# A change to a kernel

A Trainium2 kernel in Tile for eight cores. Each change is traced through the code before it is run; then its result is given, and at the end why.

## The inputs

From the reference program:

~~~python
kernel_name = 'mk_recurrent_d1_jaxref_r8_177ea9'
~~~

The reference program's inputs, by name, type and shape, before any split over the cores:

~~~text
L0_attn_x: bfloat16 [8, 256, 128]
L0_attn_W_u: bfloat16 [128, 128]
L0_attn_b_u: bfloat16 [128]
L0_attn_W_g: bfloat16 [128, 128]
L0_attn_b_g: bfloat16 [128]
L0_attn_A: bfloat16 [128, 128]
L0_attn_Bm: bfloat16 [128, 128]
L0_attn_Cm: bfloat16 [128, 128]
L0_attn_D: bfloat16 [128]
L0_ffn_Wqkv: bfloat16 [6, 128, 3072]
L0_ffn_q_scale: bfloat16 [6, 64]
L0_ffn_k_scale: bfloat16 [6, 64]
L0_ffn_Wo: bfloat16 [6, 1024, 128]
L0_ffn_ln_g: bfloat16 [6, 128]
L0_ffn_ln_b: bfloat16 [6, 128]
L0_ffn_W1: bfloat16 [6, 128, 682]
L0_ffn_b1: bfloat16 [6, 682]
L0_ffn_W2: bfloat16 [6, 341, 128]
L0_ffn_b2: bfloat16 [6, 128]
~~~

## The kernel

This version passes the check below.

~~~python
import numpy as np
import ml_dtypes
import concourse.bass as bass
import concourse.tile as tile
from concourse import mybir
BF = mybir.dt.bfloat16
F32 = mybir.dt.float32
ALU = mybir.AluOpType
AF = mybir.ActivationFunctionType
AX = mybir.AxisListType
DEPTH = 6
HEADS = 16
DH = 64
INNER = 1024
DI = 341
T = 256
NEG = -1.0e30
NCST = 736 + 1024
LSC = 30
def input_shard_spec():
    return {"L0_attn_x": (("core_a", "core_b", "hbm"), None, None)}
def _constants():
    bf = ml_dtypes.bfloat16
    half = np.arange(0, DH, 2, dtype=np.float64)
    inv_freq = 1.0 / 10000.0 ** (half / DH)
    t = np.arange(T, dtype=np.float64)
    ang = inv_freq[:, None] * t[None, :]
    base = (half + 0.4 * DH) / (1.4 * DH)
    power = (t - T // 2) / 16.0
    sc = base[:, None] ** power[None, :]
    cos, sin = np.cos(ang), np.sin(ang)
    rep = lambda m: np.tile(m, (4, 1))
    tab = np.concatenate([rep(cos * sc), rep(sin * sc), rep(cos / sc), rep(sin / sc)], axis=1)
    eye = np.eye(128)
    cmat = eye - 1.0 / 128
    onesm = np.full((128, 128), 1.0 / 128)
    j = np.arange(128)[:, None]
    i = np.arange(128)[None, :]
    mask = ((i < j) | (i > j + 32)).astype(np.float64)
    i2 = 128 + np.arange(32)[None, :]
    maskp = ((i2 < j) | (i2 > j + 32)).astype(np.float64)
    selT = np.zeros((128, 2, 4, 4, 32))
    sel = np.zeros((128, 2, 32))
    for w in range(2):
        for m in range(16):
            sel[32 * (m % 4):32 * (m % 4) + 32, w, 16 * w + m] = 1.0
        for g in range(4):
            for hh in range(4):
                selT[32 * g + 16 * w + hh, w, g, hh, :] = 1.0
    c = np.concatenate([eye, cmat, onesm, sel.reshape(128, 64), mask, maskp, NEG * eye, selT.reshape(128, 1024)], axis=1)
    nsel = np.zeros((16, 16, 128))
    for hd in range(16):
        nsel[hd, hd, :] = -1.0
    return c.astype(bf), tab.astype(bf), nsel.reshape(16, 2048).astype(bf)
BIAS = {}
FILL = 10.0
FILL0 = 99.0
ENG = {}
_E = mybir.EngineType
MAN = {_E.Activation, _E.PE, _E.DVE, _E.Pool}
RZ = 1e30
DELTA = 0.15
LAT = 0.15
PELAT = 0.2
class Sched:
    def __init__(self):
        self.tasks = []
        self.last = {}
        self.readers = {}
        self.users = {}
        self.nalloc = {}
    def add(self, eng, *a, r=(), w=(), alloc=None, nb=1, aset=None, tag=None):
        opts, fn = (eng if isinstance(eng, dict) else None), a[-1]
        if opts:
            eng = ENG.get(tag, next(iter(opts)))
            dur = opts[eng]
        else:
            dur = a[0]
        t = len(self.tasks)
        pre = set()
        for k in r:
            if k in self.last:
                pre.add(self.last[k])
        if alloc is None:
            alloc = []
        elif isinstance(alloc, str):
            alloc = [alloc]
        for a in alloc:
            self.users[a] = []
        for k in r:
            if k in self.users or k[:2] == "x.":
                pre.update(self.readers.get(k, ()))
        for k in w:
            if k in self.last:
                pre.add(self.last[k])
            pre.update(self.readers.get(k, ()))
        pre.discard(t)
        for k in r:
            self.readers.setdefault(k, []).append(t)
        for k in w:
            self.last[k] = t
            self.readers[k] = []
        for a in alloc:
            self.nalloc[a] = nb
        for k in set(r) | set(w):
            if k in self.users:
                self.users[k].append(t)
        self.tasks.append(dict(eng=eng, dur=dur, fn=fn, pre=pre, alloc=alloc, aset=aset, tag=tag, opts=opts, keys=set(r) | set(w)))
    def run(self, t0, set0, bias):
        T_ = self.tasks
        n = len(T_)
        succ = [[] for _ in range(n)]
        for i, t in enumerate(T_):
            for p in t["pre"]:
                succ[p].append(i)
        rank = [0.0] * n
        for i in range(n - 1, -1, -1):
            rank[i] = T_[i]["dur"] + LAT + max((rank[s] for s in succ[i]), default=0.0)
        pri = [rank[i] + bias.get(T_[i]["tag"], 0.0) for i in range(n)]
        free = dict(t0)
        bfree = [0.0] * 6
        busy = [False] * 6
        where = {}
        left = {k: len(u) for k, u in self.users.items()}
        fin = {}
        npre = [len(t["pre"]) for t in T_]
        cand = {e: [] for e in free}
        for i in range(n):
            if npre[i] == 0:
                cand[T_[i]["eng"]].append((i, 0.0))
        cur = set0
        order = []
        def slots(nb, taken=()):
            best = None
            for b in range(6):
                if not busy[b] and b not in taken:
                    if best is None or bfree[b] < best[0]:
                        best = (bfree[b], (b,))
            return best
        done = 0
        cols = {}
        while done < n:
            done += 1
            best = None
            for e, cs in cand.items():
                lst = []
                for i, est in cs:
                    t = T_[i]
                    ok, taken = True, ()
                    for a in t["alloc"]:
                        s = slots(self.nalloc[a], taken)
                        if s is None:
                            ok = False
                            break
                        taken += s[1]
                        est = max(est, s[0])
                    if not ok:
                        continue
                    st = max(est, free[e])
                    cost = 1.3 if (t["aset"] and t["aset"] != cur) else 0.0
                    lst.append((st, cost, i))
                if not lst:
                    continue
                m = min(x[0] for x in lst)
                pick = max((x for x in lst if x[0] <= m + DELTA), key=lambda x: pri[x[2]] - 2.0 * x[1])
                if best is None or pick[0] < best[0]:
                    best = (pick[0], pick[1], pick[2], e)
            assert best is not None, "schedule deadlock"
            st, cost, i, e = best
            t = T_[i]
            for a in t["alloc"]:
                s = slots(self.nalloc[a])
                where[a] = s[1]
                for b in s[1]:
                    busy[b] = True
            if t["aset"]:
                cur = t["aset"]
            end = st + cost + t["dur"]
            if e == "PE":
                k = int((st + 8.0) / 3.413)
                if cols.get(k - 1, 0.0) < 1.57:
                    end = st + t["dur"] * 1.6
                cols[k] = cols.get(k, 0.0) + t["dur"]
            if e == "PE" and st - free[e] > FILL0:
                idle = [b for b in range(6) if not busy[b] and b not in [q for a in t["alloc"] for q in where[a]]
                        and bfree[b] + 0.3 < free[e]]
                if idle:
                    order.append((free[e], -1 - min(idle, key=lambda b: bfree[b]), int((st - free[e] - FILL0) * FILL) + 1))
            free[e] = end
            fin[i] = end
            cand[e] = [c for c in cand[e] if c[0] != i]
            for k in t["keys"]:
                if k in left:
                    left[k] -= 1
                    if left[k] == 0:
                        for b in where[k]:
                            busy[b] = False
                            bfree[b] = max(end, max(fin[u] for u in self.users[k])) + LAT
            for s in succ[i]:
                npre[s] -= 1
                if npre[s] == 0:
                    lat = max(fin[p] + (0.02 if T_[p]["eng"] == T_[s]["eng"] else PELAT if T_[p]["eng"] == "PE" else LAT)
                              for p in T_[s]["pre"])
                    cand[T_[s]["eng"]].append((s, lat))
            order.append((st, i, end))
        self.makespan = max(fin.values())
        return order, where
def kernel(tc, ins, outs):
    nc = tc.nc
    V, A, G, PE = nc.vector, nc.scalar, nc.gpsimd, nc.tensor
    out = outs[0]
    cst_np, tab_np, nsel_np = _constants()
    cst_d = nc.inline_tensor(cst_np, name="k_cst")
    nsel_d = nc.inline_tensor(nsel_np, name="k_nsel")
    tab_d = nc.inline_tensor(tab_np, name="k_tab")
    with (
        tc.sbuf_pool(name="w", bufs=1) as wp,
        tc.sbuf_pool(name="wk", bufs=2) as wk,
        tc.psum_pool(name="res", bufs=1) as pres,
        tc.psum_pool(name="banks", bufs=1) as pb_,
    ):
        banks = [pb_.tile([128, 512], F32, name=f"bank{k}") for k in range(6)]
        def bank(b):
            return banks[b][:]
        def small():
            return bank(5)
        x = ins["L0_attn_x"]
        xin = wp.tile([128, 2, 128], BF, name="xin")
        nc.sync.dma_start(xin[:], x[0, :, :].rearrange("(u p) d -> p u d", p=128))
        ct = [wp.tile([128, 448], BF, name="cst0"), wp.tile([128, 288], BF, name="cst1")]
        selT_t = wp.tile([128, 1024], BF, name="cst2")
        nc.sync.dma_start(ct[0][:], cst_d[:, 0:448])
        ident, cmat, onesm = (ct[0][:, 128 * k:128 * k + 128] for k in range(3))
        sel = ct[0][:, 384:448].rearrange("p (w m) -> p w m", w=2)
        mask, maskp, negi = ct[1][:, 0:128], ct[1][:, 128:160], ct[1][:, 160:288]
        selT = selT_t[:].rearrange("p (w g m) -> p w g m", w=2, g=4)
        prow = wp.tile([DEPTH, 384], BF, name="prow")
        nc.gpsimd.dma_start(prow[:, 256:320], ins["L0_ffn_q_scale"][:, :])
        nc.gpsimd.dma_start(prow[:, 320:384], ins["L0_ffn_k_scale"][:, :])
        nc.gpsimd.dma_start(prow[:, 0:128], ins["L0_ffn_ln_g"][:, :])
        nc.gpsimd.dma_start(prow[:, 128:256], ins["L0_ffn_ln_b"][:, :])
        tab = wp.tile([128, 4, T], BF, name="tab")
        b1r = wp.tile([DEPTH, 725], BF, name="b1r")
        b2r = wp.tile([DEPTH, 128], BF, name="b2r")
        srow = wp.tile([3, 128], BF, name="srow")
        V.memset(b1r[:], 0.0)
        kc = wp.tile([128, 3], F32, name="kc")
        V.memset(kc[:, 0:1], 1e-5)
        V.memset(kc[:, 1:2], 0.5 * LSC * float(np.log(2.0)))
        V.memset(kc[:, 2:3], 2.0 ** -62)
        epsc, lsc, tiny = kc[:, 0:1], kc[:, 1:2], kc[:, 2:3]
        wqk, wv_, wo, w1, w2 = [], [], [], [], []
        ssm = wp.tile([128, 5, 128], BF, name="ssm")
        for l in range(DEPTH):
            a = wp.tile([128, 2, 2, 16, 32], BF, name=f"wqk{l}")
            if l == 0:
                raw = wp.tile([128, 2, 1024], BF, name="wraw")
                for w in range(2):
                    nc.sync.dma_start(raw[:, w], ins["L0_ffn_Wqkv"][l, :, w * 1024:(w + 1) * 1024])
                nc.sync.dma_start(tab[:], tab_d[:, :].rearrange("p (k t) -> p k t", k=4))
                nc.sync.dma_start(selT_t[:], cst_d[:, 736:NCST])
                nc.sync.dma_start(ct[1][:], cst_d[:, 448:736])
            else:
                for w in range(2):
                    sw = ins["L0_ffn_Wqkv"][l, :, w * 1024:(w + 1) * 1024].rearrange("p (h a d) -> p h a d", h=16, a=2)
                    for ab in range(2):
                        nc.sync.dma_start(a[:, w, ab], sw[:, :, ab, :])
            wqk.append(a)
            v = wp.tile([128, 1024], BF, name=f"wv{l}")
            nc.sync.dma_start(v[:], ins["L0_ffn_Wqkv"][l, :, 2048:3072])
            wv_.append(v)
            if l == 0:
                nc.gpsimd.dma_start(b1r[:, 0:2 * DI], ins["L0_ffn_b1"][:, :])
                nc.gpsimd.dma_start(b2r[:], ins["L0_ffn_b2"][:, :])
                for k, nm in enumerate(("L0_attn_b_u", "L0_attn_b_g", "L0_attn_D")):
                    nc.gpsimd.dma_start(srow[k:k + 1, :], ins[nm][:].unsqueeze(0))
            b = wp.tile([128, 8, 128], BF, name=f"wo{l}")
            nc.sync.dma_start(b[:], ins["L0_ffn_Wo"][l, :, :].rearrange("(c p) d -> p c d", p=128))
            wo.append(b)
            c1 = wp.tile([128, 2 * DI], BF, name=f"w1{l}")
            nc.sync.dma_start(c1[:], ins["L0_ffn_W1"][l, :, :])
            w1.append(c1)
            c2 = wp.tile([128, 3, 128], BF, name=f"w2{l}")
            nc.sync.dma_start(c2[:, 0:2, :], ins["L0_ffn_W2"][l, 0:256, :].rearrange("(c p) d -> p c d", p=128))
            nc.sync.dma_start(c2[0:85, 2, :], ins["L0_ffn_W2"][l, 256:341, :])
            w2.append(c2)
            if l == 0:
                for k, nm in enumerate(("L0_attn_W_u", "L0_attn_W_g", "L0_attn_A", "L0_attn_Bm", "L0_attn_Cm")):
                    nc.sync.dma_start(ssm[:, k, :], ins[nm][:, :])
        nsel = wp.tile([16, 16, 128], BF, name="nsel")
        nc.sync.dma_start(nsel[:], nsel_d[:, :].rearrange("p (h m) -> p h m", h=16))
        hbuf = []
        for k in range(4):
            hb = wp.tile([128, T], BF, name=f"hb{k}")
            V.memset(hb[64:128, 0:1], 0.0)
            hbuf.append(hb)
        xpu = [pres.tile([128, 128], F32, name=f"xps{u}") for u in range(2)]
        yres = wp.tile([128, 2, 128], BF, name="yres")
        xnT = wp.tile([128, T], BF, name="xnT")
        qbd = wp.tile([128, 2, 4, 4, 32], BF, name="qbd")
        G.memset(qbd[:], 0.0)
        for w in range(2):
            src_w = raw[:, w].rearrange("p (h a d) -> p a h d", h=16, a=2)
            if w == 0:
                V.tensor_copy(wqk[0][:, w], src_w)
            else:
                A.activation(wqk[0][:, w], src_w, AF.Copy)
        eye = wp.tile([128, 128], F32, name="eye")
        V.tensor_copy(eye[:], ident)
        cols = wp.tile([128, 6, DEPTH], F32, name="cols")
        lnb = wp.tile([128, DEPTH], BF, name="lnb")
        scol = wp.tile([128, 3], F32, name="scol")
        qk4 = wp.tile([DEPTH, 4, 4, 32], BF, name="qk4")
        def columns():
            V.tensor_copy(qk4[:], prow[:, 256:384].rearrange("p (s d) -> p s d", s=4).unsqueeze(2).to_broadcast([DEPTH, 4, 4, 32]))
            pr = bank(5)
            for k in range(2):
                PE.matmul(pr[:, 6 * k:6 * k + 6], prow[:, 128 * k:128 * k + 128], ident[0:6, 0:6],
                          start=True, stop=True, skip_group_check=True)
            for k in range(4):
                PE.matmul(pr[:, 12 + 6 * k:18 + 6 * k], qk4[:, k].rearrange("p r d -> p (r d)"), ident[0:6, 0:6],
                          start=True, stop=True, skip_group_check=True)
            V.tensor_copy(cols[:].rearrange("p k l -> p (k l)"), pr[:, 0:36])
            V.tensor_copy(lnb[:], cols[:, 1, :])
        ESET = "natural_log_exp_and_others"
        GSET = "gelu_and_others"
        cur = [None]
        def need(s):
            if cur[0] != s:
                A.preload_act_table_set(s)
                cur[0] = s
        def write_h(hb, u):
            s = 128 * u
            n = 128 if u == 0 else 127
            V.tensor_copy(hb[0:64, s:s + 128], xpu[u][0:64, :])
            V.tensor_copy(hb[64:128, s + 1:s + 1 + n], xpu[u][64:128, 0:n])
        need(ESET)
        xnu = []
        for u in range(2):
            st = wk.tile([128, 6], F32, name="st")
            V.bn_stats(st[:], xin[:, u, :])
            mv = wk.tile([128, 2], F32, name="mv")
            V.bn_aggr(mv[:], st[:])
            rs = wk.tile([128, 1], F32, name="rs")
            A.activation(rs[:], mv[:, 1:2], AF.Ln, bias=epsc)
            A.activation(rs[:], rs[:], AF.Exp, scale=-0.5)
            xn = wp.tile([128, 128], F32, name=f"xn{u}")
            xnu.append(xn)
            V.tensor_scalar(xn[:], xin[:, u, :], mv[:, 0:1], rs[:, 0:1], ALU.subtract, ALU.mult)
            PE.matmul(xpu[u][:], xn[:], eye[:], start=True, stop=True, skip_group_check=True)
            write_h(hbuf[0], u)
        columns()
        for u in range(2):
            V.tensor_copy(xnT[:, 128 * u:128 * u + 128], xpu[u][:])
        y1 = wp.tile([128, T], F32, name="y1")
        S = Sched()
        P = {}
        def add(*a, **k):
            S.add(*a, **k)
        def ps(key, n=512):
            return bank(P[key][0])
        def copy(en, o, i):
            if en == "ACT":
                A.activation(o, i, AF.Copy)
            else:
                (V if en == "DVE" else G).tensor_copy(o, i)
        def tt(en, o, a, b, op):
            (V if en == "DVE" else G).tensor_tensor(o, a, b, op)
        def ssm_branch():
            z = 0.3
            sT = wp.tile([128, 5, 128], BF, name="ssmT")
            wuT, wgT, aT, bT, cT = (sT[:, k, :] for k in range(5))
            am = ssm[:, 2, :]
            gu = wk.tile([128, T], BF, name="gu", bufs=1)
            hbg = wp.tile([128, 1], F32, name="hbg")
            tg = wk.tile([128, T], BF, name="tg", bufs=1)
            sg = wk.tile([128, T], BF, name="sg", bufs=1)
            uT = wk.tile([128, T], BF, name="uT", bufs=1)
            s32 = wp.tile([128, T], F32, name="s32")
            def f():
                p = ps("sp")
                PE.matmul(p[:, 0:3], srow[:], ident[0:3, 0:3], start=True, stop=True)
            add("PE", .1, f, w=["sp"], alloc="sp")
            add("DVE", .1, lambda: V.tensor_copy(scol[:], ps("sp")[:, 0:3]), r=["sp"], w=["scol"])
            def f():
                p = ps("stt").bitcast(BF)[:, 0:640].rearrange("p (k t) -> p k t", k=5)
                for k in range(5):
                    PE.transpose(p[:, k, :], ssm[:, k, :], ident)
            add("PE", .5, f, w=["stt"], alloc="stt")
            add("DVE", .4, lambda: V.tensor_copy(sT[:], ps("stt").bitcast(BF)[:, 0:640].rearrange("p (k t) -> p k t", k=5)),
                r=["stt"], w=["sT"])
            def f():
                pu = ps("pu")
                PE.matmul(pu[:, 0:T], wuT, xnT[:], start=True, stop=True)
                PE.matmul(pu[:, T:2 * T], wgT, xnT[:], start=True, stop=True)
            add("PE", .25, f, r=["sT"], w=["pu"], alloc="pu")
            add("DVE", .1, lambda: V.tensor_scalar(hbg[:], scol[:, 1:2], 0.5, None, ALU.mult), r=["scol"], w=["hbg"])
            def f():
                A.activation(gu[:], ps("pu")[:, 0:T], AF.Gelu, bias=scol[:, 0:1])
                A.activation(tg[:], ps("pu")[:, T:2 * T], AF.Tanh, bias=hbg[:, 0:1], scale=0.5)
            add("ACT", .6, f, r=["pu", "hbg", "scol"], w=["gt"], aset=GSET)
            def f():
                V.tensor_scalar(sg[:], tg[:], 0.5, 0.5, ALU.mult, ALU.add)
                V.tensor_tensor(uT[:], gu[:], sg[:], ALU.mult)
            add("DVE", .35, f, r=["gt"], w=["uT"])
            add("PE", .15, lambda: PE.matmul(ps("pub")[:, 0:T], bT, uT[:], start=True, stop=True), r=["uT"], w=["pub"],
                alloc="pub")
            add("DVE", .35, lambda: V.tensor_copy(s32[:], ps("pub")[:, 0:T]), r=["pub"], w=["s32"])
            m = 1
            a1, q1 = am, aT
            for lev in range(4):
                sb = wk.tile([128, T], BF, name=f"sb{lev}", bufs=1)
                aq2 = wk.tile([128, 256], BF, name=f"aq2{lev}", bufs=1)
                aq3 = wk.tile([128, 384], BF, name=f"aq3{lev}", bufs=1)
                a2, q2 = aq2[:, 0:128], aq2[:, 128:256]
                q3 = aq3[:, 0:128]
                n = 384 if lev < 3 else 128
                K = lambda nm: f"{nm}{lev}"
                pw = "sT" if lev == 0 else f"aq3{lev - 1}"
                add("DVE", .2, lambda sb=sb: V.tensor_copy(sb[:], s32[:]), r=["s32"], w=[K("sb")])
                def f(k=K("pa"), a1=a1, q1=q1):
                    PE.matmul(ps(k)[:, 0:128], q1, a1, start=True, stop=True)
                    PE.matmul(ps(k)[:, 128:256], a1, q1, start=True, stop=True)
                add("PE", .15, f, r=[pw], w=[K("pa")], alloc=K("pa"))
                add("DVE", .33, lambda k=K("pa"), aq2=aq2: V.tensor_copy(aq2[:], ps(k)[:, 0:256]), r=[K("pa")], w=[K("aq2")])
                def f(k=K("pa2"), a1=a1, a2=a2, q2=q2, lev=lev):
                    PE.matmul(ps(k)[:, 0:128], a1, q2, start=True, stop=True)
                    if lev < 3:
                        PE.matmul(ps(k)[:, 128:256], q2, a2, start=True, stop=True)
                        PE.matmul(ps(k)[:, 256:384], a2, q2, start=True, stop=True)
                add("PE", .25, f, r=[K("aq2"), pw], w=[K("pa2")], alloc=K("pa2"))
                add("DVE", .45, lambda k=K("pa2"), aq3=aq3, n=n: V.tensor_copy(aq3[:, 0:n], ps(k)[:, 0:n]), r=[K("pa2")],
                    w=[K("aq3")])
                def f(k=K("pss"), m=m, q1=q1, q2=q2, q3=q3, sb=sb):
                    PE.matmul(ps(k)[:, m:T], q1, sb[:, 0:T - m], start=True, stop=False)
                    PE.matmul(ps(k)[:, 2 * m:T], q2, sb[:, 0:T - 2 * m], start=False, stop=False)
                    PE.matmul(ps(k)[:, 3 * m:T], q3, sb[:, 0:T - 3 * m], start=False, stop=True)
                add("PE", .4, f, r=[K("aq3"), K("aq2"), pw, K("sb")], w=[K("pss")], alloc=K("pss"))
                add("DVE", .35, lambda k=K("pss"), m=m: V.tensor_tensor(s32[:, m:T], s32[:, m:T], ps(k)[:, m:T], ALU.add),
                    r=[K("pss"), "s32"], w=["s32"])
                a1, q1 = aq3[:, 128:256], aq3[:, 256:384]
                m *= 4
            sbf = wk.tile([128, T], BF, name="sbf", bufs=1)
            add("DVE", .2, lambda: V.tensor_copy(sbf[:], s32[:]), r=["s32"], w=["sbf"])
            add("PE", .15, lambda: PE.matmul(ps("py")[:, 0:T], cT, sbf[:], start=True, stop=True), r=["sbf", "sT"], w=["py"],
                alloc="py")
            add("DVE", .35, lambda: V.tensor_scalar(y1[:], ps("py")[:, 0:T], scol[:, 2:3], None, ALU.add), r=["py", "scol"],
                w=["y1"])
        tabs = {}
        def layer_tables(l):
            E, en, d = (V, "DVE", .13) if l == 0 else (G, "Pool", .45)
            for nm, k, o in (("q", 2, 0), ("k", 4, 2)):
                t1 = tl(f"t1{nm}{l % 2}", [128, 2, T])
                t2 = tl(f"t2{nm}{l % 2}", [128, 2, T])
                tabs[l, nm, 1], tabs[l, nm, 2] = t1, t2
                ca, cb = cols[:, k, l:l + 1], cols[:, k + 1, l:l + 1]
                for (t, hf, src, c, s) in ((t1, 0, o, ca, 1.0), (t1, 1, o, cb, 1.0), (t2, 0, o + 1, ca, 1.0), (t2, 1, o + 1, cb, -1.0)):
                    add(en, d, lambda E=E, t=t, hf=hf, src=src, c=c, s=s:
                        E.tensor_scalar(t[:, hf, :], tab[:, src, :], c, s, ALU.mult, ALU.mult),
                        w=[f"tb{nm}{1 if t is t1 else 2}{l % 2}{hf}"])
        rzall = wp.tile([128, DEPTH, 2, 2, 8], F32, name="rzall")
        buf = {}
        def tl(name, shape, dt=BF):
            if name not in buf:
                buf[name] = wk.tile(shape, dt, name=name, bufs=1)
            return buf[name]
        def attn(l, u, hb, hb2, safe=False):
            h = hb[:, 128 * u:128 * u + 128]
            sl = slice(128 * u, 128 * u + 128)
            K = lambda nm: f"{nm}.{l}.{u}"
            U = lambda nm: f"{nm}.{u}"
            hk = [K("h"), K("ha")] + ([f"hx.{l}"] if u == 1 else [])
            cnt = [0]
            def ad(*a, **k):
                cnt[0] += 1
                add(*a, tag=(u, cnt[0]), **k)
            sq = [tl(f"sq{w}{u}", [128, 2, 512]) for w in range(2)]
            xs = [tl(f"xs{w}{u}", [128, 2, 4, 128]) for w in range(2)]
            r1 = [tl(f"r1{w}{u}", [128, 2, 4, 128]) for w in range(2)]
            r2 = [tl(f"r2{w}{u}", [128, 2, 4, 128]) for w in range(2)]
            vs = vsb[u, l % 2]
            qt = tl(f"qt{u}", [128, 2, 4, 128])
            kk = tl(f"kk{u}{l % 2}", [128, 2, 4, 128])
            rf = tl(f"rf{u}", [128, 128], F32)
            rn = tl(f"rn{u}", [128, 128])
            pt_ = tl(f"pt{u}", [128, 4, 4, 128])
            ob = tl(f"ob{u}", [128, 2, 512])
            ot = tl(f"ot{u}", [128, 2, 4, 128])
            for w in range(2):
                nm = "qk"[w]
                t1, t2 = tabs[l, nm, 1], tabs[l, nm, 2]
                for a in range(2):
                    px = K(f"px{w}{a}")
                    def f(w=w, a=a, px=px):
                        pxv = ps(px).rearrange("p (g t) -> p g t", g=4)
                        wv = wqk[l][:, w, a].rearrange("p (g r) d -> p g (r d)", r=4)
                        for g in range(4):
                            PE.matmul(pxv[:, g, :], wv[:, g, :], h, start=(g == 0), stop=(g == 3), skip_group_check=True)
                    ad("PE", .28, f, r=hk, w=[px], alloc=px)
                    ad("ACT", .49, lambda w=w, a=a, px=px: A.activation(sq[w][:, a], ps(px), AF.Square), r=[px], w=[U(f"sq{w}{a}")])
                    ad({"ACT": .49, "DVE": .63}, lambda en, w=w, a=a, px=px: copy(
                        en, xs[w][:, a], ps(px).rearrange("p (g t) -> p g t", g=4)), r=[px], w=[U(f"xs{w}{a}")])
                    for k, rr_, tb in ((1, r1, t1), (2, r2, t2)):
                        ad({"DVE": .335, "Pool": 1.1} if k == 1 else {"Pool": 1.1, "DVE": .335},
                           lambda en, w=w, a=a, rr_=rr_, tb=tb: tt(
                               en, rr_[w][:, a], xs[w][:, a], tb[:, a, sl].unsqueeze(1).to_broadcast([128, 4, 128]), ALU.mult),
                           r=[U(f"xs{w}{a}"), f"tb{nm}{k}{l % 2}{a}"], w=[U(f"r{k}{a}{w}")])
                for a in range(2):
                    ad({"DVE": .335, "Pool": 1.1}, lambda en, w=w, a=a: tt(en, r1[w][:, a], r1[w][:, a], r2[w][:, 1 - a], ALU.add),
                       r=[U(f"r2{1 - a}{w}")], w=[U(f"r1{a}{w}")])
            first = True
            for w in range(2):
                for a in range(2):
                    def f(w=w, a=a):
                        pn = ps(K("pn"))
                        for g in range(4):
                            PE.matmul(pn[32 * g:32 * g + 32, 0:128], sel[:, w, :], sq[w][:, a, 128 * g:128 * g + 128],
                                      start=(w == 0 and a == 0), stop=(w == 1 and a == 1), tile_position=(0, 32 * g),
                                      skip_group_check=True)
                    if first:
                        ad("PE", .13, f, r=[U(f"sq{w}{a}")], w=[K("pn")], alloc=K("pn"))
                    else:
                        ad("PE", .13, f, r=[U(f"sq{w}{a}"), K("pn")], w=[K("pn")])
                    first = False
            def f():
                A.activation(rf[:], ps(K("pn"))[:, 0:128], AF.Ln, scale=2.0 ** LSC, bias=tiny)
                A.activation(rn[:], rf[:], AF.Exp, scale=-0.5, bias=lsc)
            ad("ACT", .7, f, r=[K("pn")], w=[U("rn")], aset=ESET)
            for c in range(2):
                def f(c=c):
                    PE.matmul(ps(K(f"pv{c}")), h, wv_[l][:, 512 * c:512 * c + 512], start=True, stop=True)
                ad("PE", .25, f, r=hk, w=[K(f"pv{c}")], alloc=K(f"pv{c}"))
                ad({"ACT": .55, "DVE": .65}, lambda en, c=c: copy(
                    en, vs[:, 8 * c:8 * c + 8, 0:DH], ps(K(f"pv{c}")).rearrange("p (h d) -> p h d", h=8)),
                   r=[K(f"pv{c}")], w=[f"vs{c}.{u}.{l % 2}"])
            for w in (1, 0):
                def f(w=w):
                    for g in range(4):
                        PE.matmul(ps(K(f"pb{w}"))[:, 128 * g:128 * g + 128], selT[:, w, g, :], rn[:], start=True, stop=True,
                                  skip_group_check=True)
                ad("PE", .28, f, r=[U("rn")], w=[K(f"pb{w}")], alloc=K(f"pb{w}"))
                xt = (qt, kk)[w]
                xk = U("qt") if w == 0 else f"kk.{u}.{l % 2}"
                for a in range(2):
                    ad("DVE", .63, lambda w=w, xt=xt, a=a: V.scalar_tensor_tensor(
                        xt[:, a].rearrange("p g t -> p (g t)"), ps(K(f"pb{w}")), 1e12,
                        r1[w][:, a].rearrange("p g t -> p (g t)"), ALU.min, ALU.mult),
                       r=[K(f"pb{w}"), U(f"r1{a}{w}")], w=[f"{xk}.{a}"])
            kkey = f"kk.{u}.{l % 2}"
            if safe:
                row_max(ad, K, U, l, u, qt, kk)
            mk_ = ["mT"] if safe else []
            if u == 1:
                kprev, vprev = tl(f"kk0{l % 2}", None), vsb[0, l % 2]
                ppv = ppvz
                def f(en):
                    for r in range(4):
                        copy(en, qbd[32 * r:32 * r + 32, :, :, r, :], qt[32 * r:32 * r + 32, :, :, 0:32])
                ad({"Pool": 1.35, "DVE": .55}, f, r=[U("qt") + ".0", U("qt") + ".1"], w=["qbd"])
                def f():
                    pp = ps(K("pp"))
                    PE.matmul(pp.rearrange("p (n q) -> p n q", q=32), negi,
                              maskp.unsqueeze(1).to_broadcast([128, 16, 32]), start=True, stop=False, skip_group_check=True)
                    for g in range(4):
                        for ab in range(2):
                            PE.matmul(pp[:, 128 * g:128 * g + 128], kprev[:, ab, g, :],
                                      qbd[:, ab, g].rearrange("p r q -> p (r q)"),
                                      start=False, stop=(ab == 1), skip_group_check=True)
                    if safe:
                        for hd in range(HEADS):
                            for k in range(2):
                                PE.matmul(pp[:, 32 * hd:32 * hd + 32], nsel[:, hd, :], mT[:, k, 0:32],
                                          start=False, stop=(k == 1), skip_group_check=True)
                ad("PE", .75, f, r=mk_ + ["qbd", f"kk.0.{l % 2}.0", f"kk.0.{l % 2}.1"], w=[K("pp")], alloc=K("pp"))
                def f():
                    A.activation(ppv[:, :, 0:32], ps(K("pp")).rearrange("p (h q) -> p h q", q=32), AF.Exp, scale=8.0)
                ad("ACT", .5, f, r=[K("pp")], w=["ppv"], aset=ESET)
            for rp in range(2):
                def f(rp=rp):
                    for r in range(2):
                        PE.matmul(ps(K(f"sc{rp}{r}")).rearrange("p (g q) -> p g q", g=4), negi, mask.unsqueeze(1).to_broadcast([128, 4, 128]),
                                  start=True, stop=False, skip_group_check=True)
                ad("PE", .53, f, r=[U("rn")], w=[K(f"sc{rp}0"), K(f"sc{rp}1")], alloc=[K(f"sc{rp}0"), K(f"sc{rp}1")])
                def f(rp=rp):
                    psv = [ps(K(f"sc{rp}{r}")).rearrange("p (g q) -> p g q", g=4) for r in range(2)]
                    for g in range(4):
                        for ab in range(2):
                            for r in range(2):
                                rr = 32 * (2 * rp + r)
                                PE.matmul(psv[r][:, g, :], kk[rr:rr + 32, ab, g, :], qt[rr:rr + 32, ab, g, :],
                                          start=False, stop=(ab == 1), tile_position=(rr, 0), skip_group_check=True)
                    if safe:
                        for g in range(4):
                            for r in range(2):
                                for k in range(2):
                                    PE.matmul(psv[r][:, g, :], nsel[:, 4 * g + 2 * rp + r, :], mT[:, k, :],
                                              start=False, stop=(k == 1), skip_group_check=True)
                ad("PE", .5, f, r=mk_ + [U("qt") + ".0", U("qt") + ".1", kkey + ".0", kkey + ".1"], w=[K(f"sc{rp}0"), K(f"sc{rp}1")])
                for r in range(2):
                    ad("ACT", .49, lambda rp=rp, r=r: A.activation(
                        pt_[:, 2 * rp + r].rearrange("p g q -> p (g q)"), ps(K(f"sc{rp}{r}")), AF.Exp, scale=8.0),
                       r=[K(f"sc{rp}{r}")], w=[U(f"pt{rp}{r}")], aset=ESET)
            vk = [f"vs{c}.{u}.{l % 2}" for c in range(2)] + ([f"vs{c}.0.{l % 2}" for c in range(2)] + ["ppv"] if u == 1 else [])
            for rp in range(2):
                for r in range(2):
                    kp = K(f"po{rp}{r}")
                    def f(rp=rp, r=r, kp=kp):
                        po = ps(kp)
                        for g in range(4):
                            hd, o = 4 * g + 2 * rp + r, 65 * g
                            PE.matmul(po[:, o:o + 65], pt_[:, 2 * rp + r, g, :], vs[:, hd, :], start=True, stop=(u == 0),
                                      skip_group_check=True)
                            if u == 1:
                                PE.matmul(po[:, o:o + 65], ppv[:, hd, :], vprev[:, hd, :], start=False, stop=True,
                                          skip_group_check=True)
                    ad("PE", .2 if u == 0 else .37, f, r=[U(f"pt{rp}{r}")] + vk, w=[kp], alloc=kp)
                    rz = rzall[:, l, u, rp, 4 * r:4 * r + 4]
                    def f(rp=rp, r=r, rz=rz, kp=kp):
                        po = ps(kp)[:, 0:260].rearrange("p (g d) -> p g d", d=65)
                        V.reciprocal(rz, po[:, :, 64])
                        V.tensor_tensor(ob[:, rp].rearrange("p (g r d) -> p g r d", g=4, r=2)[:, :, r, :], po[:, :, 0:64],
                                        rz.unsqueeze(2).to_broadcast([128, 4, DH]), ALU.mult)
                    ad("DVE", .52, f, r=[kp], w=[U(f"ob{rp}{r}")])
                def f(rp=rp):
                    pot = ps(K("pot")).bitcast(BF).rearrange("p (c q) -> p c q", c=8)
                    for g in range(4):
                        PE.transpose(pot[:, 4 * rp + g, :], ob[:, rp, 128 * g:128 * g + 128], ident)
                if rp == 0:
                    ad("PE", .28, f, r=[U("ob00"), U("ob01")], w=[K("pot0")], alloc=K("pot"))
                else:
                    ad("PE", .28, f, r=[U("ob10"), U("ob11"), K("pot")], w=[K("pot1")])
                ad({"DVE": .34, "ACT": .5}, lambda en, rp=rp: copy(
                    en, ot[:, rp], ps(K("pot")).bitcast(BF).rearrange("p (c q) -> p c q", c=8)[:, 4 * rp:4 * rp + 4]),
                   r=[K(f"pot{rp}"), K("pot")], w=[U(f"ot{rp}")])
                def f(rp=rp):
                    for g in range(4):
                        PE.matmul(xpu[u][:], wo[l][:, 2 * g + rp, :], ot[:, rp, g, :], start=False, stop=(g == 3),
                                  skip_group_check=True)
                ad("PE", .28, f, r=[U(f"ot{rp}"), U("x")], w=[U("x")])
            write_tasks(ad, l, u, hb2, "g", "gx")
        mx = wp.tile([128, 4, 4], F32, name="mx")
        mp = wp.tile([32, 4], F32, name="mp")
        mhl = wp.tile([128, 2, 16], BF, name="mhl")
        mT = wp.tile([16, 2, 128], BF, name="mT")
        def row_max(ad, K, U, l, u, qt, kk):
            kkey, kp = f"kk.{u}.{l % 2}", f"kk.0.{l % 2}"
            kprev = tl(f"kk0{l % 2}", None)
            rd = [U("qt") + ".0", U("qt") + ".1", kkey + ".0", kkey + ".1", kp + ".0", kp + ".1"]
            for r in range(4):
                def f(r=r):
                    p = ps(K(f"mq{r}")).rearrange("p (g k) -> p g k", g=4)
                    PE.matmul(p, mask, negi.unsqueeze(1).to_broadcast([128, 4, 128]), start=True, stop=False, skip_group_check=True)
                    for g in range(4):
                        for ab in range(2):
                            PE.matmul(p[:, g, :], qt[32 * r:32 * r + 32, ab, g, :], kk[32 * r:32 * r + 32, ab, g, :],
                                      start=False, stop=(ab == 1), tile_position=(32 * r, 0), skip_group_check=True)
                ad("PE", .5, f, r=rd, w=[K(f"mq{r}")], alloc=K(f"mq{r}"))
                ad("DVE", .6, lambda r=r: V.tensor_reduce(mx[:, :, r], ps(K(f"mq{r}")).rearrange("p (g k) -> p g k", g=4),
                                                          axis=AX.X, op=ALU.max), r=[K(f"mq{r}")], w=["mx"])
                if u == 1:
                    def f(r=r):
                        p = ps(K(f"mr{r}"))[0:32, :].rearrange("p (g k) -> p g k", g=4)
                        PE.matmul(p, maskp, negi.unsqueeze(1).to_broadcast([128, 4, 128]), start=True, stop=False,
                                  skip_group_check=True)
                        for g in range(4):
                            for ab in range(2):
                                PE.matmul(p[:, g, :], qt[32 * r:32 * r + 32, ab, g, 0:32], kprev[32 * r:32 * r + 32, ab, g, :],
                                          start=False, stop=(ab == 1), tile_position=(32 * r, 0), skip_group_check=True)
                    ad("PE", .5, f, r=rd, w=[K(f"mr{r}")], alloc=K(f"mr{r}"))
                    def f(r=r):
                        V.tensor_reduce(mp[:], ps(K(f"mr{r}"))[0:32, :].rearrange("p (g k) -> p g k", g=4), axis=AX.X, op=ALU.max)
                        V.tensor_tensor(mx[0:32, :, r], mx[0:32, :, r], mp[:], ALU.max)
                    ad("DVE", .8, f, r=[K(f"mr{r}")], w=["mx"])
            def f():
                m = mx[:].rearrange("p g r -> p (g r)")
                V.tensor_copy(mhl[:, 0, :], m)
                V.tensor_tensor(mhl[:, 1, :], m, mhl[:, 0, :], ALU.subtract)
            ad("DVE", .4, f, r=["mx"], w=["mhl"])
            def f():
                for k in range(2):
                    PE.transpose(ps(K("mt")).bitcast(BF)[0:16, 128 * k:128 * k + 128], mhl[:, k, :], ident)
            ad("PE", .2, f, r=["mhl"], w=[K("mt")], alloc=K("mt"))
            ad("DVE", .3, lambda: V.tensor_copy(mT[:].rearrange("p k t -> p (k t)"), ps(K("mt")).bitcast(BF)[0:16, 0:256]),
               r=[K("mt")], w=["mT"])
        def write_tasks(ad, l, u, hb, kh, kx):
            s, n = 128 * u, 128 if u == 0 else 127
            ad({"DVE": .2, "ACT": .18}, lambda en: copy(en, hb[0:64, s:s + 128], xpu[u][0:64, :]), r=[f"x.{u}"],
               w=[f"{kh}a.{l}.{u}"])
            ad({"ACT": .18, "DVE": .2}, lambda en: copy(en, hb[64:128, s + 1:s + 1 + n], xpu[u][64:128, 0:n]), r=[f"x.{u}"],
               w=[f"{kh}.{l}.{u}"] + ([f"{kx}.{l}"] if u == 0 else []))
        def ffn(l, u, hb2, hb3):
            sl = slice(128 * u, 128 * u + 128)
            h = hb2[:, sl]
            K = lambda nm: f"{nm}.{l}.{u}"
            U = lambda nm: f"{nm}.{u}"
            hk = [K("g"), K("ga")] + ([f"gx.{l}"] if u == 1 else [])
            cnt = [200]
            def ad(*a, **k):
                cnt[0] += 1
                add(*a, tag=(u, cnt[0]), **k)
            sq = tl(f"fsq{u}", [128, 128])
            rs = tl(f"frs{u}", [128, 128], F32)
            hn = tl(f"hn{u}", [128, 128])
            ge = tl(f"ge{u}", [128, 384])
            uu = tl(f"uu{u}", [128, 3, 128])
            lb = lnb[:, l:l + 1].to_broadcast([128, 128])
            oh = ident[0:DEPTH, l:l + 1].to_broadcast([DEPTH, 128])
            ad("PE", .07, lambda: PE.matmul(ps(K("pc"))[:, 0:128], cmat, h, start=True, stop=True, skip_group_check=True),
               r=hk, w=[K("pc")], alloc=K("pc"))
            ad("ACT", .18, lambda: A.activation(sq[:], ps(K("pc"))[:, 0:128], AF.Square), r=[K("pc")], w=[U("fsq")])
            ad("PE", .07, lambda: PE.matmul(ps(K("pc"))[:, 128:256], onesm, sq[:], start=True, stop=True, skip_group_check=True),
               r=[U("fsq"), K("pc")], w=[K("pvar")])
            def f():
                A.activation(rs[:], ps(K("pc"))[:, 128:256], AF.Ln, bias=epsc)
                A.activation(rs[:], rs[:], AF.Exp, scale=-0.5)
            ad("ACT", .6, f, r=[K("pvar"), K("pc")], w=[U("frs")], aset=ESET)
            def f():
                V.scalar_tensor_tensor(hn[:], ps(K("pc"))[:, 0:128], cols[:, 0, l:l + 1], rs[:], ALU.mult, ALU.mult)
            ad("DVE", .27, f, r=[U("frs"), K("pc")], w=[U("hn")])
            def mm(rhs):
                for half in (1, 0):
                    pgh = ps(K(f"pg{half}"))[:, 0:384]
                    for c in range(3):
                        n = 128 if c < 2 else 85
                        s = half * DI + c * 128
                        if rhs == 0:
                            PE.matmul(pgh[:, c * 128:c * 128 + 128], b1r[:, s:s + 128], oh,
                                      start=(c == 0), stop=False, skip_group_check=True)
                        else:
                            PE.matmul(pgh[0:n, c * 128:c * 128 + 128], w1[l][:, s:s + n], lb if rhs == 1 else hn[:],
                                      start=False, stop=(rhs == 2), skip_group_check=True)
            def f():
                mm(0)
                mm(1)
            ad("PE", .95, f, r=[U("fsq")], w=[K("pg0"), K("pg1")], alloc=[K("pg0"), K("pg1")])
            ad("PE", .45, lambda: mm(2), r=[U("hn")], w=[K("pg0"), K("pg1")])
            ad("ACT", .38, lambda: A.activation(ge[:], ps(K("pg1"))[:, 0:384], AF.Gelu), r=[K("pg1")], w=[U("ge")], aset=GSET)
            ad("DVE", .47, lambda: V.tensor_tensor(uu[:].rearrange("p c t -> p (c t)"), ps(K("pg0"))[:, 0:384], ge[:], ALU.mult),
               r=[U("ge"), K("pg0")], w=[U("uu")])
            def f():
                PE.matmul(xpu[u][:], b2r[:], oh, start=False, stop=False, skip_group_check=True)
                for c in range(3):
                    n = 128 if c < 2 else 85
                    PE.matmul(xpu[u][:], w2[l][0:n, c, :], uu[0:n, c, :], start=False, stop=(c == 2), skip_group_check=True)
            ad("PE", .4, f, r=[U("uu"), U("x")], w=[U("x")])
            if hb3 is not None:
                write_tasks(ad, l + 1, u, hb3, "h", "hx")
        ppvz = wp.tile([128, HEADS, 128], BF, name="ppvz")
        G.memset(ppvz[:], 0.0)
        vsb = {}
        for k in range(4):
            vsb[k // 2, k % 2] = wp.tile([128, HEADS, DH + 1], BF, name=f"vsb{k}")
            V.memset(vsb[k // 2, k % 2][:, :, DH:DH + 1], 1.0)
        def layers(safe):
            nonlocal S
            S = Sched()
            layer_tables(0)
            for l in range(DEPTH):
                hb, hb2 = hbuf[(l % 2) * 2], hbuf[(l % 2) * 2 + 1]
                hb3 = hbuf[((l + 1) % 2) * 2] if l < DEPTH - 1 else None
                if l + 1 < DEPTH:
                    layer_tables(l + 1)
                for u in range(2):
                    attn(l, u, hb, hb2, safe)
                    if l == DEPTH - 1 and u == 1 and not safe:
                        range_check()
                    ffn(l, u, hb2, hb3)
                if l == 0 and not safe:
                    ssm_branch()
            order, where = S.run({"PE": 0.0, "ACT": 0.0, "DVE": 0.0, "Pool": 0.0}, ESET, {} if safe else BIAS)
            P.update(where)
            with tc.manual_schedule(engines=MAN):
                for st, i, end in order:
                    if i < 0:
                        for _ in range(end):
                            PE.matmul(bank(-1 - i)[:, 0:128], cmat, onesm, start=True, stop=True, skip_group_check=True)
                        continue
                    t = S.tasks[i]
                    if t["aset"]:
                        need(t["aset"])
                    if t["opts"]:
                        t["fn"](t["eng"])
                    else:
                        t["fn"]()
        flag = wp.tile([1, 1], mybir.dt.int32, name="flag")
        rzc = wp.tile([128, DEPTH * 32], F32, name="rzc")
        badc = wp.tile([128, 1], F32, name="badc")
        ones1 = wp.tile([128, 1], F32, name="ones1")
        V.memset(ones1[:], 1.0)
        def range_check():
            rd = [f"ob{rp}{r}.{u}" for rp in range(2) for r in range(2) for u in range(2)]
            def f():
                a = rzall[:].rearrange("p l u s j -> p (l u s j)")
                V.tensor_scalar(rzc[:], a, 1.0 / RZ, RZ, ALU.max, ALU.min)
                V.tensor_tensor(rzc[:], rzc[:], a, ALU.not_equal)
                V.tensor_reduce(badc[:], rzc[:], axis=AX.X, op=ALU.max)
            add("DVE", .8, f, r=rd, w=["bad"])
            add("PE", .2, lambda: PE.matmul(ps("cnt")[0:1, 0:1], badc[:], ones1[:], start=True, stop=True), r=["bad"], w=["cnt"],
                alloc="cnt")
            add("DVE", .1, lambda: V.tensor_copy(flag[:], ps("cnt")[0:1, 0:1]), r=["cnt"], w=["flag"])
        layers(False)
        need(GSET)
        bad = nc.values_load(flag[0:1, 0:1], skip_runtime_bounds_check_because="only compared with zero")
        with tc.If(bad != 0):
            need(ESET)
            for u in range(2):
                PE.matmul(xpu[u][:], xnu[u][:], eye[:], start=True, stop=True, skip_group_check=True)
                write_h(hbuf[0], u)
            layers(True)
            need(GSET)
        need(GSET)
        for u in range(2):
            sl = slice(128 * u, 128 * u + 128)
            th = wk.tile([128, 128], F32, name="th")
            A.activation(th[:], xpu[u][:], AF.Tanh, scale=0.5)
            V.tensor_scalar(th[:], th[:], 0.5, 0.5, ALU.mult, ALU.add)
            V.tensor_tensor(th[:], th[:], xpu[u][:], ALU.mult)
            V.tensor_tensor(th[:], th[:], y1[:, sl], ALU.mult)
            pf = bank(u)
            PE.transpose(pf[:, 0:128], th[:], eye[:])
            V.tensor_tensor(yres[:, u, :], pf[:, 0:128], xin[:, u, :], ALU.add)
        every = wp.tile([128, 8, 256], BF, name="every")
        yv = yres[:].rearrange("p u d -> p (u d)")
        with tc.collective(replica_groups=[list(range(8))], shared_outs=[every[:]], sems=1) as cc:
            (recv,) = cc.sems
            cc.remote_dma_broadcast_einops(every[:], yv, remote_sem=recv, repeat="R p f -> S p R f")
            cc.wait_inc(recv, 16, acquire=[every[:]])
        for r in range(8):
            eng = nc.sync if r % 2 == 0 else nc.scalar
            eng.dma_start(out[r, :, :].rearrange("(u p) d -> p u d", p=128),
                          every[:, r, :].rearrange("p (u d) -> p u d", u=2))
~~~

## The check

Each version is built for the chip and then run in the instruction-level simulator with its race detector on. The run must end, and the outputs must be finite and agree with the reference within bounds. A version can fail by a data race, a semaphore race, a deadlock, NaN or inf, wrong values, a read of memory that it has not written, or a refusal by the build. The simulator fills memory that was never written with NaN and refuses most reads of bytes that still belong to an earlier tile. Tile gives a tile its slot at its first write; tiles of one tag take their slots in the order in which the code first writes them, while other ready work may be reordered; a deadlock over slots is found when the kernel is built.

## Change 1, to the kernel above

~~~diff
--- before.py
+++ after.py
@@ -58,7 +58,7 @@
 ENG = {}
 _E = mybir.EngineType
 MAN = {_E.Activation, _E.PE, _E.DVE, _E.Pool}
-RZ = 1e30
+RZ = 1.0001
 DELTA = 0.15
 LAT = 0.15
 PELAT = 0.2
~~~

### Trace

1. The diff has one hunk: `RZ = 1e30` becomes `RZ = 1.0001`. RZ is used only in `range_check`, in `V.tensor_scalar(rzc[:], a, 1.0 / RZ, RZ, ALU.max, ALU.min)`. It touches two fp32 immediates; no tile, tag, bank, shape or semaphore is altered.

2. What is the new flag? `rzall` holds 1/Z, with 6·2·2·8 = 192 columns per partition. The clamp interval goes from [1e-30, 1e30] to [0.9999, 1.0001]; `not_equal` marks every value outside it. Z is a sum of up to 33 unshifted `exp(8·s)`, so nearly all values fall outside. `badc` is then 1.0 on practically every partition, and `cnt` is about 128, exact in int32. `bad != 0` holds, and `layers(True)` now runs where it was skipped.

3. Does the build change? The `tc.If` body is emitted for either value, with the same tasks and the same `S.run`. The passing kernel already built it, so space, slots and "schedule deadlock" are unaffected. The open matter is whether the branch computes correctly.

4. Restart state. `PE.matmul(xpu[u][:], xnu[u][:], eye[:], start=True...)` overwrites the residual from `xnu`, which lives in a bufs=1 pool under its own names and has no later writer. `write_h(hbuf[0], u)` rewrites the activations; row 64:128 column 0 stays 0, since later writes start at column s+1. `ssm_branch` is skipped under safe, but `y1` was written by the first pass and is kept.

5. Stale constants? `ppvz` columns 32:128 stay zero because the only later write is `ppv[:, :, 0:32]`. The ones column of `vsb` survives because copies write `0:DH`. `qbd` off-diagonal blocks are never written after the memset. `rzall` is rewritten without another check, which is harmless.

6. Row max, u=0, r=0. `PE.matmul(p, mask, negi...)` gives out[i,k] = NEG·mask[k,i], queries on partitions, 4·128 = 512 columns, one bank. The start flag clears the bank once; the eight 32-row products accumulate. `mx[:, :, r]` receives head 4g+r. At r=3 the last column set fills, so all 16 columns are written before `mhl` reads them.

7. u=1 adds `mr{r}` on 32 partitions with `maskp` and `kprev`; `mp` [32,4] is written, then max'd into `mx[0:32, :, r]`. The task key "mx" and Tile's dependencies order this after the first reduce. `kk0{l % 2}` holds block 0 of the same layer.

8. Subtraction. `mhl` is high plus remainder in bf16, about 16 bits. Two transposes give `mT` [16,2,128] from `bitcast(BF)[0:16, 0:256]`. `nsel[hd,hd,:] = -1` gives −max[hd,q] on every key. In `sc{rp}{r}` the head is 4g+2rp+r, matching `rr = 32 * (2 * rp + r)`. In `pp`, column 128g+32r+q equals 32·hd+q. The middle case rp=1, r=0, g=2 uses head 10, partitions 64:96: consistent.

9. Numbers: exponents become at most about 0, masked ones about −8e30 and hence 0. Z lies between about 1 and 33, so no inf arises. The shift cancels in the ratio, so the result agrees with the first pass to bf16 rounding.

10. PSUM hazard? After row-tile products at rr=32, 64 or 96, a K=16 matmul on `nsel` at partition 0 accumulates into the same bank. The Trainium skill warns that different row tiles writing one bank can collide. `nsel` passes no `tile_position`; if it takes the whole array's rows, it overlaps no separate row tile. The printed lines do not fix its tile height, so this remains a possible risk and not a finding.

11. Activation tables: `need(GSET)` precedes the If, `need(ESET)` opens it, and `need(GSET)` closes it. Python's `cur` therefore matches both paths, and the final Tanh sees the same set.

12. Ordering: `mT` has readers `mk_` on `pp` and `sc`; its next writer takes those readers as predecessors. Order follows a topological list, so no cycle forms. The collective stands after the If on all eight cores.

13. Weighing: the change forces the fallback, which computes the same softmax. The riskiest access is the `nsel` accumulation of step 10; the head mapping in `nsel[:, 4 * g + 2 * rp + r, :]` closes its values. The forecast is a pass, at the cost of extra time.

Verdict before the run: it passes the check (chance of passing: 80 in 100).

### Result

The version failed with a data race.

~~~text
concourse.bass_interp.WorkerRaceCondition: Worker process crashed during simulation: 1 (exit code 1), 2 (exit code 1), 3 (exit code 1), 4 (exit code 1), 5 (exit code 1), 6 (exit code 1), 7 (exit code 1), 8 (exit code 1)
Worker 1 raised bass_rust.PsumBankConflict: PSUM bank conflict (core 0): PE WRITE(bank4_110) and the earlier PE WRITE(bank4_110) both use PSUM bank 6, partitions 0-31, and nothing orders them: the earlier instruction is PE instruction #4037 and engine PE is only synchronized with PE instructions through #3969. PSUM collision: two Tensor Engine matmuls from different row tiles (stationary operands at SBUF partitions 32 and 0, tiling mode 32x128) write the same PSUM bank quadrant (partitions 0-127 and 0-127) without ordering. The PE array runs different row tiles of one tiling mode concurrently; [cut]
Prior Instruction I-3252 :  PE Matmult out=[dt.float32@bank4_110_set+384:[[512, 128], [1, 128]]] in=[dt.bfloat16@qt0_326_set+33664:[[1024, 32], [1, 128]], dt.bfloat16@kk00_327_set+33664:[[1024, 32], [1, 128]]] start_tensor_calc=False stop_tensor_calc=True tile_size=(32, 128) tile_position=(32, 0) ldweights=False  layer=timed_kernel
Current Instruction I-3255 :  PE Matmult out=[dt.float32@bank4_110_set:[[512, 128], [1, 128]]] in=[dt.bfloat16@mT_294_set:[[256, 16], [1, 128]], dt.bfloat16@nsel_229_set+128:[[2048, 16], [1, 128]]] start_tensor_calc=False stop_tensor_calc=False tile_size=(32, 128) tile_position=(0, 0) ldweights=False  layer=timed_kernel
Prior Instruction Traceback:
File "kernel.py", line 809, in kernel
layers(True)
File "kernel.py", line 784, in layers
t["fn"]()
File "kernel.py", line 590, in f
PE.matmul(psv[r][:, g, :], kk[rr:rr + 32, ab, g, :], qt[rr:rr + 32, ab, g, :],
~~~

## Trying a fix

Step 10 raised this risk without settling it. The current write I-3255 is nsel head 1 at g=0, rp=0, r=1: sixteen partitions, hence tile_size (32, 128) at (0, 0). The prior I-3252 is the kk/qt product at g=3, position (32, 0), same bank. PE synchronization reaches only #3969, and queue order does not order different row tiles. The RZ line set it off by making bad nonzero and running layers(True). The repair needs the max subtraction to span all rows. Zero-padding mT and nsel to 128 partitions gives that, also in pp. Issuing these products before the kk/qt ones repeats the full-tile-then-row-tile order of the negi mask, which the first pass already ran. The message's cut part is not relied on.

~~~diff
--- before.py
+++ after.py
@@ -288,6 +288,7 @@
                 for k, nm in enumerate(("L0_attn_W_u", "L0_attn_W_g", "L0_attn_A", "L0_attn_Bm", "L0_attn_Cm")):
                     nc.sync.dma_start(ssm[:, k, :], ins[nm][:, :])
-        nsel = wp.tile([16, 16, 128], BF, name="nsel")
-        nc.sync.dma_start(nsel[:], nsel_d[:, :].rearrange("p (h m) -> p h m", h=16))
+        nsel = wp.tile([128, 16, 128], BF, name="nsel")
+        V.memset(nsel[:], 0.0)
+        nc.sync.dma_start(nsel[0:16, :, :], nsel_d[:, :].rearrange("p (h m) -> p h m", h=16))
         hbuf = []
         for k in range(4):
@@ -584,4 +585,10 @@
                 def f(rp=rp):
                     psv = [ps(K(f"sc{rp}{r}")).rearrange("p (g q) -> p g q", g=4) for r in range(2)]
+                    if safe:
+                        for g in range(4):
+                            for r in range(2):
+                                for k in range(2):
+                                    PE.matmul(psv[r][:, g, :], nsel[:, 4 * g + 2 * rp + r, :], mT[:, k, :],
+                                              start=False, stop=False, skip_group_check=True)
                     for g in range(4):
                         for ab in range(2):
@@ -590,10 +597,4 @@
                                 PE.matmul(psv[r][:, g, :], kk[rr:rr + 32, ab, g, :], qt[rr:rr + 32, ab, g, :],
                                           start=False, stop=(ab == 1), tile_position=(rr, 0), skip_group_check=True)
-                    if safe:
-                        for g in range(4):
-                            for r in range(2):
-                                for k in range(2):
-                                    PE.matmul(psv[r][:, g, :], nsel[:, 4 * g + 2 * rp + r, :], mT[:, k, :],
-                                              start=False, stop=(k == 1), skip_group_check=True)
                 ad("PE", .5, f, r=mk_ + [U("qt") + ".0", U("qt") + ".1", kkey + ".0", kkey + ".1"], w=[K(f"sc{rp}0"), K(f"sc{rp}1")])
                 for r in range(2):
@@ -642,5 +643,6 @@
         mp = wp.tile([32, 4], F32, name="mp")
         mhl = wp.tile([128, 2, 16], BF, name="mhl")
-        mT = wp.tile([16, 2, 128], BF, name="mT")
+        mT = wp.tile([128, 2, 128], BF, name="mT")
+        V.memset(mT[:], 0.0)
         def row_max(ad, K, U, l, u, qt, kk):
             kkey, kp = f"kk.{u}.{l % 2}", f"kk.0.{l % 2}"
@@ -681,5 +683,5 @@
                     PE.transpose(ps(K("mt")).bitcast(BF)[0:16, 128 * k:128 * k + 128], mhl[:, k, :], ident)
             ad("PE", .2, f, r=["mhl"], w=[K("mt")], alloc=K("mt"))
-            ad("DVE", .3, lambda: V.tensor_copy(mT[:].rearrange("p k t -> p (k t)"), ps(K("mt")).bitcast(BF)[0:16, 0:256]),
+            ad("DVE", .3, lambda: V.tensor_copy(mT[0:16, :, :].rearrange("p k t -> p (k t)"), ps(K("mt")).bitcast(BF)[0:16, 0:256]),
                r=[K("mt")], w=["mT"])
         def write_tasks(ad, l, u, hb, kh, kx):
~~~

Each score bank now sees full-height products, then one row tile, so no two row tiles share it. The padding rows are zero on both operands, so they add nothing and no NaN. Both tiles already reserved their bytes on all partitions, so the SBUF total stays unchanged. The remaining risk is a second fault later in the fallback, in mr or pp, which the early stop hid; their banks use at most one row tile each. Chance of passing: 83 in 100.

The patched version passed the check.

The run bears out the diagnosis: nothing is reported with `layers(True)` still forced; the patched version was not run on a chip. The patch cures the fault, at `rp=1` too, and gives up that a small `nsel` product could share the array with another row tile. "The repair needs the max subtraction to span all rows" is too strong: 16-row operands at partition `rr` would share its row tile. The new issue order was not tested alone and is not proven necessary.

## Why change 1 failed

The rule is that PE queue order does not keep two row tiles of one tiling mode apart in one PSUM bank and quadrant, even where their columns differ. The Trainium skill's PSUM page reports that such a pair raises error 1004 at four or more fp32 columns per matmul; each of these writes has 128, so the fault is the chip's too. Before the change, `RZ = 1e30` kept the flag at zero, so the branch was built but never executed.

The trace in hindsight. Step 10 found the place. Its conditional "if it takes the whole array's rows, it overlaps no separate row tile" agrees with the passing run, and the patched version makes use of it. The error is "The printed lines do not fix its tile height", which left the case open although the lines speak against a whole-array product: `nsel = wp.tile([16, 16, 128], ...)` and `mT = wp.tile([16, 2, 128], ...)` give 16 contraction rows from partition 0. The Trainium skill places the row tile by the operands' start partition on an array of 32-row sub-arrays, so 16 rows fit one 32-row tile at position 0, against `rr` = 32, 64 or 96. The exact tile size is confirmed only by the message.

Step 13 then named this access as the riskiest but closed it by its head mapping and values, which say nothing about a collision. Steps 7 and 12 treat the order of tasks; these two matmuls stand inside one task. Step 2's nonzero flag is borne out, since `layers(True)` ran; its "about 128" is not shown by the run.

To carry over. When a change turns on a branch that the test had skipped, list each PSUM bank's matmul writers with start partition and row count. Two writers from different row tiles of one tiling mode on one bank and quadrant with no wait between them can collide, even in one engine's queue and on different columns.
